# A change to a kernel

A Trainium2 kernel in raw Bass. Each change is traced through the code before it is run; then its result is given, and at the end why.

## The inputs

The reference program's inputs, by name, type and shape:

~~~text
L0_attn_x: float32 [2, 1024, 256]
L0_attn_Wq: float32 [256, 256]
L0_attn_bq: float32 [256]
L0_attn_Bq: float32 [16, 256]
L0_attn_Aq: float32 [256, 16]
L0_attn_Wk: float32 [256, 256]
L0_attn_bk: float32 [256]
L0_attn_Bk: float32 [16, 256]
L0_attn_Ak: float32 [256, 16]
L0_attn_Wv: float32 [256, 256]
L0_attn_bv: float32 [256]
L0_attn_Bv: float32 [16, 256]
L0_attn_Av: float32 [256, 16]
L0_attn_Wo: float32 [256, 256]
L0_attn_bo: float32 [256]
L0_attn_Bo: float32 [16, 256]
L0_attn_Ao: float32 [256, 16]
L0_ffn_W_q: float32 [256, 128]
L0_ffn_keys: float32 [2, 64, 64]
L0_ffn_down_embed: float32 [512, 256]
L0_ffn_up_embed: float32 [512, 256]
L0_ffn_gate_w: float32 [256, 1024]
L0_ffn_up_w: float32 [256, 1024]
L0_ffn_down_w: float32 [1024, 256]
~~~

## The kernel

This version passes the check below. Parts that the changes do not touch are left out, as marked.

~~~python
from contextlib import ExitStack
import concourse.bass as bass
from concourse import mybir
F32 = mybir.dt.float32
F32R = mybir.dt.float32r
ALU = mybir.AluOpType
ACT = mybir.ActivationFunctionType
AXIS_X = mybir.AxisListType.X
ds = bass.ds
P = 128
BATCH, SEQ, DIM = 2, 1024, 256
TOKENS = BATCH * SEQ
KT = DIM // P
TILES = TOKENS // P
JT = SEQ // P
CHUNK = 512
# ... lines 17 to 21 left out
INTER, EXPERTS, KEYS, RETRIEVAL, TOP = 1024, 512, 64, 128, 8
# ... lines 23 to 25 left out
UNITS = FT + ET
EPS = 1e-5
HALF_INTER = INTER // 2
def product3(pe, out, w, x):
    last = len(w) - 1
# ... lines 31 to 46 left out
class Norm:
    def __init__(self, name, sem, space, halves):
# ... lines 49 to 52 left out
        self.hi_done, self.lo_done = sem(f"{name}_hi_done"), sem(f"{name}_lo_done")
    def across(self, part, j):
        return part[:, :, :, j * P:(j + 1) * P]
    def along(self, part, t):
        return part[:, :, :, :].rearrange("p k b s -> p k (b s)")[:, :, t * P:(t + 2) * P]
    def tokens(self, c):
        hi = self.xhi[:, :, :, :].rearrange("p k b s -> p k (b s)")
        lo = self.xlo[:, :, :, :].rearrange("p k b s -> p k (b s)")
        at = slice(c * CHUNK, (c + 1) * CHUNK)
        return [(hi[:, k, at], lo[:, k, at]) for k in range(KT)]
# ... lines 63 to 66 left out
def variances_on_vector(v, n, stats, some, batch):
# ... lines 68 to 72 left out
    v.tensor_tensor(work[1], even_mean, odd_mean, ALU.subtract).then_inc(n.var_done, 1)
# ... lines 74 to 85 left out
def normalize_on_vector(v, n, x_sb, q, tiles, batch):
# ... lines 87 to 89 left out
    for i, t in enumerate(tiles):
        v.tensor_scalar(n.xn[:, q % 2, i, :], x_sb[:, t, :], n.mean[:, t:t + 1], n.rstd[:, t:t + 1],
                        ALU.subtract, ALU.mult).then_inc(n.xn_done, 1)
# ... lines 93 to 100 left out
    return bank.rearrange("p (k i s) -> p k i s", k=KT, i=PAIR_TILES)
def by_features(bank):
    return bank.rearrange("p (k s) -> p k s", k=KT)
class FfnWeights:
# ... lines 105 to 111 stand in the diff
        self.late = [[block.rearrange("p (i x) -> p i x", i=JT // 2) for block in pair]
                     for pair in (blocks[4:6], blocks[6:8])]
# ... lines 114 to 121 stand in the diff
        return self.late[1][i // (JT // 2)][:, i % (JT // 2), :]
    def stand(self, early, middle, late):
        wide = {"gate0": early[0], "up0": early[1], "gate1": middle[0], "up1": middle[1]}
        self.raw = {piece: at.rearrange("p (k f) -> p k f", k=KT) for piece, at in wide.items()}
        self.raw |= {f"late{i}": late[i % 2] for i in range(JT)}
    def views(self, piece):
        if piece.startswith("late"):
            i = int(piece[4:])
            return self.late_hi(i), self.late_lo(i)
        w, half = piece[:-1], int(piece[-1])
        at = slice(half * HALF_INTER, (half + 1) * HALF_INTER)
        return self.hi[w][:, :, at], self.lo[w][:, :, at]
    def fetch(self, sp, dram, piece, raw):
        if not piece.startswith("late"):
            w, half = piece[:-1], int(piece[-1])
            source = dram[w].rearrange("(k p) f -> p k f", p=P)[:, :, half * HALF_INTER:(half + 1) * HALF_INTER]
        else:
            i = int(piece[4:])
            if i in (4, 5):
                source = dram["down_embed"].rearrange("(k p) f -> p k f", p=P)[:, i - 4, :]
            else:
                name, first = ("down", 2 * i) if i < 4 else ("up_embed", 2 * (i - 6))
                raw = raw.rearrange("p (f d) -> p f d", d=DIM)
                source = dram[name].rearrange("(f p) d -> p f d", p=P)[:, first:first + 2, :]
        return sp.dma_start(raw, source)
    def load(self, sp, dram, piece):
# ... lines 148 to 169 stand in the diff
    def subtract(self, engine, piece):
        hi, lo = self.views(piece)
        engine.wait_ge(self.hi_done, self.PIECES.index(piece) + 1)
        done = self.lo_done_on_vector if piece == self.ON_VECTOR else self.lo_done
        engine.tensor_tensor(lo, self.raw[piece], hi.bitcast(F32), ALU.subtract).then_inc(done, 1)
    def order_on_gpsimd(self, piece):
        return [p for p in self.PIECES if p != self.ON_VECTOR].index(piece)
    def wait_split(self, pe, piece):
        if piece == self.ON_VECTOR:
            pe.wait_ge(self.lo_done_on_vector, 1)
        else:
            pe.wait_ge(self.lo_done, self.order_on_gpsimd(piece) + 1)
class RawProjections:
    def __init__(self, nc, scope, sem, space):
        flat = space[:, :, :, :].rearrange("p a j d -> p (a j d)")
        self.whole, self.lora_b, self.lora_a = {}, {}, {}
        for i, p in enumerate("qkv"):
# ... lines 187 to 190 left out
        self.hi = {p: scope.enter_context(nc.sbuf_tensor(f"w{p}_hi", [P, KT, DIM], F32R)) for p in "qkv"}
        self.lo = {p: scope.enter_context(nc.sbuf_tensor(f"w{p}_lo", [P, KT, DIM], F32R)) for p in "qkv"}
        self.raw_in = sem("proj_weights_in")
        self.update_ready, self.whole_done = sem("proj_update_ready"), sem("proj_whole_done")
        self.hi_done, self.lo_done = sem("proj_w_hi_done"), sem("proj_w_lo_done")
    def load(self, sp, dram):
        for p in "qkv":
            sp.dma_start(self.whole[p], dram[f"w{p}_t"].rearrange("(k p) o -> p k o", p=P)
                         ).then_inc(self.raw_in, 16)
            sp.dma_start(self.lora_b[p], dram[f"lora_b{p}"]).then_inc(self.raw_in, 16)
            sp.dma_start(self.lora_a[p], dram[f"lora_a{p}_t"]).then_inc(self.raw_in, 16)
# ... lines 202 to 214 left out
    def round_on_scalar(self, act, i):
        p = "qkv"[i]
        act.wait_ge(self.whole_done, i + 1)
        act.activation(self.hi[p][:, :, :], self.whole[p], ACT.Copy).then_inc(self.hi_done, 1)
    def subtract_on_gpsimd(self, pool, i):
        p = "qkv"[i]
        pool.wait_ge(self.hi_done, i + 1)
        pool.tensor_tensor(self.lo[p][:, :, :], self.whole[p], self.hi[p][:, :, :].bitcast(F32), ALU.subtract
                           ).then_inc(self.lo_done, 1)
    def split(self, p, at):
        return [(self.hi[p][:, k, at], self.lo[p][:, k, at]) for k in range(KT)]
class OutputProjection:
# ... lines 227 to 235 left out
    def load(self, sp, dram):
        sp.dma_start(self.w[:, :, :], dram["wo_t"].rearrange("(k p) o -> p k o", p=P)).then_inc(self.raw_in, 16)
        sp.dma_start(self.lora_b[:, :], dram["lora_bo"]).then_inc(self.raw_in, 16)
        sp.dma_start(self.lora_a[:, :], dram["lora_ao_t"]).then_inc(self.raw_in, 16)
# ... lines 240 to 280 left out
def ffn_block(nc, block, sem_of, dram, keep, weights, layer, norm, raw=None, proj=None, attn=None):
# ... lines 282 to 286 left out
    PIECES = weights.PIECES
    with ExitStack() as scope:
        def sb(n, shape, dt=F32):
            return scope.enter_context(nc.sbuf_tensor(f"{name}_{n}", shape, dt))
        def sem(n):
            return sem_of(f"{name}_{n}")
        def psum(n):
            return scope.enter_context(nc.psum_tensor(f"{name}_{n}", [P, 2, CHUNK], F32))
        n = norm
        hi, lo = weights.hi, weights.lo
# ... lines 297 to 306 left out
        mix = sb("mix", [P, 2, 2, EXPERTS])
# ... lines 308 to 327 left out
        weights.stand([sums[:, i, :, :, :].rearrange("p h a b -> p (h a b)") for i in range(2)],
                      [mix[:, i, :, :].rearrange("p h e -> p (h e)") for i in range(2)],
# ... lines 330 to 339 left out
        def tiles_of(j):
            return j, JT + j
        def route_base(c):
            return c * UNITS - 4 if c else 0
        def step_beside(u, steps):
            for c in range(CHUNKS):
                if u - route_base(c) in steps:
                    return c, steps.index(u - route_base(c))
# ... lines 348 to 361 left out
        def post_step(u, at):
            c, place = divmod(u, UNITS)
            if first and c and 0 <= place - at < 2:
                return JT + 2 * (c - 1) + place - at
            return None
        def post_tile(q):
            return 2 * (q - JT)
        @block.sync
        def _(sp):
            if first:
                sp.dma_start(wq_rows, dram["retrieval_t"].rearrange("(h d) x -> d h x", h=2)
                             ).then_inc(wq_in, 16)
                sp.dma_start(keys_sb, dram["keys"].rearrange("t d k -> d t k")).then_inc(keys_in, 16)
                x_tiles = dram["x"].rearrange("(t p) d -> p t d", p=P)
# ... lines 376 to 380 left out
                for piece in PIECES[:6]:
                    weights.load(sp, dram, piece)
                load_x(1)
                load_x(3)
                raw.load(sp, dram)
# ... lines 386 to 391 stand in the diff
                out_tiles = dram["out"].rearrange("(t p) d -> p t d", p=P)
                for c in range(CHUNKS):
                    sp.wait_ge(x_updated, (c + 1) * CT)
# ... lines 395 to 398 left out
        def _(pe):
            def turn(q):
                if 2 <= q < 6:
                    pe.wait_ge(n.lo_done, q - 1)
                elif q >= 6:
                    u = next(u for u in range(UNITS_ALL) if TURN_AT.get(u) == q or post_step(u, POST_TURN) == q)
                    pe.wait_ge(hidden_done, u - 1)
                turn_on_tensor(pe, n, q, turn_bank(q), ident[:, :])
            def rows_product(j):
# ... lines 408 to 410 left out
                if j >= EARLY_PAIRS:
                    pe.wait_ge(n.lo_done, j + 1)
                w = KEYS * 2
                for i in range(PAIR_TILES):
                    for k in range(KT):
                        rows = pe.matmul(rows_bank(j)[:, i * w:(i + 1) * w], full[:, j % 2, k, i, :],
                                         keep["route_w"][:, k, i, :, :].rearrange("p h k -> p (h k)"),
                                         start=(k == 0), stop=(k == KT - 1))
                rows.then_inc(rows_done, 1)
            def gate_weight(m):
                if m < FT:
                    at = slice(m * P, (m + 1) * P)
                    return [(hi["gate"][:, k, at], lo["gate"][:, k, at]) for k in range(KT)]
                at = slice((m - FT) * P, (m - FT + 1) * P)
                return [(weights.late_hi(4 + k)[:, at], weights.late_lo(4 + k)[:, at]) for k in range(KT)]
            def up_weight(m):
                at = slice(m * P, (m + 1) * P)
                return [(hi["up"][:, k, at], lo["up"][:, k, at]) for k in range(KT)]
            def up_bank_free(u):
# ... lines 430 to 434 left out
                elif c == 1:
                    pe.wait_ge(rows_out, JT - 1 + m)
                elif first:
                    pe.wait_ge(n.lo_done, JT + 2 * (c - 2) + m + 1)
                else:
                    pe.wait_ge(hidden_done, u - 4)
            def mix_bank_free(u):
# ... lines 442 to 446 left out
                elif c == 0:
# ... lines 448 to 452 left out
            def unit(u):
                c, m = divmod(u, UNITS)
                tokens = n.tokens(c)
                if u >= 2:
                    pe.wait_ge(gated_done, u - 1)
# ... lines 458 to 464 stand in the diff
                    elif m == FT // 2:
                        weights.wait_split(pe, "gate1")
                    elif m == FT:
                        weights.wait_split(pe, "late5")
                if c == 1 and m == 0:
                    pe.wait_ge(n.lo_done, JT)
                product3(pe, gate_ps[:, u % 2, :], gate_weight(m), tokens).then_inc(gate_ready, 1)
                if m < FT:
                    if first and c == 0 and m == 0:
                        weights.wait_split(pe, "up0")
                    elif first and c == 0 and m == FT // 2:
                        weights.wait_split(pe, "up1")
# ... lines 477 to 481 left out
                for jh in range(4):
                    turned = pe.transpose(mix_ps[:, e % 2, jh * P:(jh + 1) * P],
                                          mix[:, jh // 2, jh % 2, e * P:(e + 1) * P], ident[:, :])
                turned.then_inc(mix_turned, 1)
            def down(u):
                c, m = divmod(u, UNITS)
                piece = (m if m < FT else m - FT + 12) // 2
                if first and c == 0 and m % 2 == 0:
                    weights.wait_split(pe, f"late{piece}")
# ... lines 491 to 493 left out
                for k in range(KT):
                    at = slice(m % 2 * DIM + k * P, m % 2 * DIM + (k + 1) * P)
                    w_hi, w_lo = weights.late_hi(piece)[:, at], weights.late_lo(piece)[:, at]
# ... lines 497 to 510 left out
            pe.wait_ge(keep["ident_done"], 2)
# ... lines 512 to 522 left out
            else:
                pe.wait_ge(attention_done, 2 * GROUPS)
# ... lines 525 to 566 left out
            if first:
                for m in range(2):
                    if m == 0:
                        pe.wait_ge(hidden_done, (CHUNKS - 1) * UNITS + FT)
                        pe.wait_ge(n.lo_done, JT + 2 * (CHUNKS - 1))
# ... lines 572 to 580 left out
        def _(act):
            def high_parts(q):
                act.wait_ge(n.turned, q + 1)
                if q >= JT:
                    act.activation(n.along(n.xhi, post_tile(q)), by_features(turn_bank(q)), ACT.Copy
                                   ).then_inc(n.hi_done, 1)
# ... lines 587 to 589 left out
                act.activation(full[:, q % 2, :, :, :], by_halves(turn_bank(q)), ACT.Copy).then_inc(full_done, 1)
                act.activation(n.across(n.xhi, q), by_halves(turn_bank(q)), ACT.Copy).then_inc(n.hi_done, 1)
            def routes_out(j):
                act.wait_ge(rows_done, j + 1)
                act.activation(routes[:, j, :, :, :],
                               rows_bank(j)[:, 0:4 * KEYS].rearrange("p (b h k) -> p b h k", b=2, h=2),
                               ACT.Copy).then_inc(rows_out, 1)
# ... lines 597 to 605 left out
            def round_hidden(u):
# ... lines 607 to 609 left out
                act.activation(hidden_hi[:, u % SPLIT_RING, :], hidden[:, u % HIDDEN_RING, :], ACT.Copy
                               ).then_inc(hidden_hi_done, 1)
            def copy_out(c):
# ... lines 613 to 615 left out
                for k in range(KT):
                    act.activation(out_rows[:, k, :], out_ps[:, k, :], ACT.Copy).then_inc(out_copied, 1)
            if first:
                act.wait_ge(folded, 1)
                act.activation(keep["route_w"][:, :, :, :, :].rearrange("p k t h y -> p (k t h y)"), gate_ps[:, 0, :],
                               ACT.Copy).then_inc(fold_out, 1)
            else:
                by_tile = attn["out"][:, :, :, :].rearrange("p (f b) j d -> p f (b j) d", f=KT)
                act.wait_ge(attention_done, 2 * GROUPS)
                def output(i):
                    if i < TILES:
                        project.gather_on_scalar(act, i, by_tile[:, :, i % 2 * JT + i // 2, :])
# ... lines 628 to 632 left out
            if first:
                weights.round_on_scalar(act, PIECES[0])
            for j in range(1, EARLY_PAIRS):
# ... lines 636 to 639 left out
                if first:
                    weights.round_on_scalar(act, PIECES[j])
# ... lines 642 to 646 left out
            for u in range(UNITS_ALL):
# ... lines 648 to 652 left out
                if first and u in SPLIT_AT:
                    weights.round_on_scalar(act, PIECES[SPLIT_AT[u]])
# ... lines 655 to 660 left out
                if first and LORA_AT + 1 <= u < LORA_AT + 4:
                    raw.round_on_scalar(act, u - LORA_AT - 1)
                if u % UNITS == 1 and u > UNITS:
# ... lines 664 to 669 stand in the diff
            if first:
                proj.round_on_scalar(act, 2, gate_ps[:, 0, :])
                proj.round_on_scalar(act, 3, gate_ps[:, 1, :])
        @block.gpsimd
        def _(pool):
            def split(piece):
                weights.subtract(pool, piece)
            def expert_grid(c, jp):
# ... lines 678 to 680 left out
                for h in range(2):
                    row = row_exp[:, jp, h, :].unsqueeze(2).broadcast_to([P, GRID_ROWS, KEYS])
                    col = expo[:, jp, 1, h, :].unsqueeze(1).broadcast_to([P, GRID_ROWS, KEYS])
                    pool.tensor_tensor(mix[:, jp, h, :].rearrange("p (a b) -> p a b", b=KEYS), row, col, ALU.mult
                                       ).then_inc(grid_done, 1)
            def clip(c, jp):
                j = 2 * c + jp
                pool.wait_ge(blended, (j + 1) * 2)
                pool.tensor_tensor(outside[:, jp, :], ones[:, :], inside[:, jp, :], ALU.subtract
                                   ).then_inc(ones_set, 1)
                pool.wait_ge(ones_set, j + 2)
                pool.tensor_tensor(mix[:, jp, :, EXPERTS - 1], mix[:, jp, :, EXPERTS - 1], outside[:, jp, :], ALU.add
                                   ).then_inc(clip_done, 1)
            if first:
                pool.memset(ident[:, :], 0.0).then_inc(ident_zero, 1)
                pool.memset(keep["minus_half"][:, :], -0.5).then_inc(keep["ident_done"], 1)
                pool.wait_ge(ident_zero, 1)
                pool.affine_select(out=ident[:, :], in_=ident[:, :], compare_op=ALU.not_equal, fill=1.0, base=0,
                                   pattern=[[-1, P]], channel_multiplier=1).then_inc(keep["ident_done"], 1)
                pool.wait_ge(keep["ident_done"], 2)
            if not first:
                pool.wait_ge(attention_done, 2 * GROUPS)
            pool.memset(ones[:, :], 1.0).then_inc(ones_set, 1)
            power = keep["minus_half"][:, :]
            deviations_on_gpsimd(pool, n, power, lambda a: tiles_across(a, 0), 0)
            if first:
                split("gate0")
                split("late0")
            deviations_on_gpsimd(pool, n, power, lambda a: tiles_across(a, 1), 1)
            if first:
                split("gate1")
            for u in range(UNITS_ALL):
                if first and u == 1:
                    split("up1")
                if first and 2 <= u < 9:
                    split(f"late{u - 1}")
# ... lines 717 to 726 left out
        def _(v):
            stats = keep["stats"]
            def statistics(t):
                v.bn_stats(stats[:, t, :], x_sb[:, t, :]).then_inc(keep["stats_done"], 1)
            def low_parts(q):
                v.wait_ge(n.hi_done, q + 1)
# ... lines 733 to 737 left out
                v.tensor_tensor(lo_part, turned, hi_part.bitcast(F32), ALU.subtract).then_inc(n.lo_done, 1)
# ... lines 739 to 751 left out
            def score_keys(c, jp):
                j = 2 * c + jp
                v.wait_ge(rows_out, j + 1)
                if first and j == 0:
                    v.wait_ge(weights.lo_done, weights.order_on_gpsimd("gate0") + 1)
# ... lines 757 to 765 left out
                v.tensor_tensor(expo[:, jp, :, :, :].rearrange("p b h k -> p (b h) k"),
                                r(c, jp).rearrange("p b h k -> p (b h) k"),
                                best[:, jp, :, :, 0:1].rearrange("p b h o -> p (b h) o").broadcast_to([P, 4, KEYS]),
                                ALU.subtract).then_inc(scored, 1)
            def score_pairs(c, jp):
# ... lines 771 to 776 left out
                v.tensor_tensor(top_exp[:, jp, :, :], top[:, jp, :, :],
                                top[:, jp, :, 0:1].broadcast_to([P, 2, TOP]), ALU.subtract).then_inc(scored, 1)
# ... lines 779 to 840 left out
            if first:
# ... lines 842 to 848 left out
                v.wait_ge(keep["stats_done"], counted)
            else:
# ... lines 851 to 864 left out
                v.wait_ge(keep["stats_done"], counted)
# ... lines 866 to 883 left out
            v.wait_ge(keep["stats_done"], counted + TILES // 2)
# ... lines 885 to 887 left out
            for u in range(UNITS_ALL):
# ... lines 889 to 897 left out
                if first and u >= UNITS and u % UNITS == POST_VAR:
                    c = u // UNITS - 1
                    v.wait_ge(keep["stats_done"], TILES + (c + 1) * CT)
# ... lines 901 to 915 left out
SLOTS = 4
GROUPS = SLOTS * KT * BATCH
HALF = SEQ // 2
# ... lines 919 to 931 left out
class Projections:
    def __init__(self, sb, sem, raw, norm, blocks, v_rows):
        self.raw, self.norm, self.v_rows = raw, norm, v_rows
        by_features = [block.rearrange("p (k s) -> p k s", k=KT) for block in blocks]
        self.hi = {"q": by_features[0::4], "k": by_features[1::4]}
        self.lo = {"q": by_features[2::4], "k": by_features[3::4]}
        self.bias = {p: sb(f"bias_{p}", [P, KT], F32) for p in "qk"}
        self.bias_in = sem("proj_bias_in")
        self.ready, self.hi_done, self.lo_done = sem("proj_ready"), sem("proj_hi_done"), sem("proj_lo_done")
# ... lines 941 to 947 left out
        at = slice(c % 2 * CHUNK, (c % 2 + 1) * CHUNK)
        return self.hi[p][c // 2][:, f, at], self.lo[p][c // 2][:, f, at]
    def load_biases(self, sp, dram):
        for p in "qk":
            sp.dma_start(self.bias[p][:, :], dram[f"b{p}_columns"]).then_inc(self.bias_in, 16)
    def product_on_tensor(self, pe, m, bank):
        p, f, c = self.what(m)
        if m == 0:
            pe.wait_ge(self.raw.lo_done, 3)
        pe.wait_ge(self.norm.lo_done, JT + 2 * (c + 1))
        product3(pe, bank, self.raw.split(p, slice(f * P, (f + 1) * P)), self.norm.tokens(c)).then_inc(self.ready, 1)
    def round_on_scalar(self, act, m, bank):
# ... lines 960 to 963 left out
        act.activation(self.halves(m)[0], bank, ACT.Identity, bias=self.bias[p][:, f:f + 1]).then_inc(self.hi_done, 1)
    def low_on_vector(self, v, m, bank):
        p, f, _ = self.what(m)
        hi, lo = self.halves(m)
        if m == 0:
            v.wait_ge(self.bias_in, 32)
        v.wait_ge(self.hi_done, m + 1)
        v.scalar_tensor_tensor(out=lo, in0=bank, scalar=self.bias[p][:, f:f + 1], in1=hi.bitcast(F32),
                               op0=ALU.add, op1=ALU.subtract).then_inc(self.lo_done, 1)
    def value_rows_on_tensor(self, pe, t, bank):
        at = slice(t % CT * P, (t % CT + 1) * P)
        for k, (x_hi, x_lo) in enumerate(self.norm.tokens(t // CT)):
            w_hi, w_lo = self.raw.hi["v"][:, k, :], self.raw.lo["v"][:, k, :]
# ... lines 977 to 981 left out
    def copy_rows_on_scalar(self, act, r, bank):
        if r == 0:
            act.wait_ge(self.raw.lo_done, 3)
        act.wait_ge(self.rows_done, 2 * r + 2)
        b, j = divmod(2 * r, JT)
        act.activation(self.v_rows[:, :, b, j:j + 2, :].rearrange("p f j x -> p j f x"),
                       bank.rearrange("p (j f x) -> p j f x", j=2, f=KT), ACT.Copy).then_inc(self.rows_out, 1)
class Stacks:
# ... lines 990 to 992 left out
    def load_part(self, queue, proj, g, p, i):
        stack, hi, lo = {"q": self.q, "k": self.k}[p], proj.hi[p][batch_of(g)], proj.lo[p][batch_of(g)]
        part = {"q": (hi, hi, lo), "k": (hi, lo, hi)}[p][i]
        for j in range(2):
            row, at = j * TILE_ROWS + i * HD, (g % SLOTS * 2 + j) * HD
            queue.dma_start(stack[row:row + HD, :].bitcast(F32),
                            part[at:at + HD, features_of(g), :].bitcast(F32)).then_inc(self.loaded, 16)
    def load(self, queue, proj, g, only="qk"):
# ... lines 1001 to 1003 left out
def attention_block(nc, block, sem, dram, keep, attn, proj, norm, halves, weights):
    KEY_TILES = SEQ // P
    STRIP = 32
    PAIRS = 2 * KEY_TILES
    SCORES = KEY_TILES * 2 * 2
    EARLY = 6
# ... lines 1010 to 1017 stand in the diff
    def out_turn_element(g):
        return element(g + 1, 4 * OUT_TURN_AT) - 1 if g < GROUPS - 1 else element(g, SCORES - 1) + 1
    def max_turn_element(g):
        return element(g - 1, 4 * MAX_TURN_AT) - 1 if g else 0
    def drained(n):
        return n + 1 - sum(out_turn_element(g) <= n for g in range(GROUPS))
    def probs_out(g, kt):
        return drained(element(g, 4 * kt + 3))
    OUT_TURNS = {out_turn_element(g): g for g in range(GROUPS)}
    with ExitStack() as scope:
        def sb(n, shape, dt):
            return scope.enter_context(nc.sbuf_tensor(n, shape, dt))
        def psum(n, shape, dt):
            return scope.enter_context(nc.psum_tensor(n, shape, dt))
        spaces = [(sb(f"q_stack{s}", [P, SEQ], F32R)[:, :], sb(f"k_stack{s}", [P, SEQ], F32R)[:, :])
                  for s in range(2)]
        spaces += [(halves[0][:, k, 0, :], halves[1][:, k, 0, :]) for k in range(KT)]
        stacks = [Stacks(sem, space, s) for s, space in enumerate(spaces)]
# ... lines 1036 to 1042 stand in the diff
        one_rows = sb("one_rows", [KEY_TILES, P], F32)
        mixed = sb("mixed_t", [P, HALF], F32)
        inverse = sb("inverse_sum", [P, KEY_TILES // 2, 4], F32)
        bias_o, bias_v = sb("bias_o", [P, DIM], F32), sb("bias_v", [P, DIM], F32)
        front_ps = psum("front_ps", [P, RING + 1, HALF], F32)
        score_ps, mixed_ps = front_ps[:, 0:RING, :], front_ps[:, RING, :]
        max_ps = psum("max_ps", [P, 2, 2, HALF], F32)
        stacks_in = [stack.loaded for stack in stacks]
        max_in = [sem(f"max_in{s}") for s in range(SLOTS)]
        ones_set, ones_in = sem("ones_set"), [sem(f"ones_in{s}") for s in range(SLOTS)]
        v_set = sem("v_set")
        values_in = sem("values_in")
        pair_scored, pair_max = sem("pair_scored"), sem("pair_max")
# ... lines 1056 to 1062 stand in the diff
        FRONT = [("product", m) for m in range(10)] + [("turn", 0), ("turn", 1), ("product", 10), ("product", 11)]
        FRONT += [("rows", r) for r in range(4)] + [("product", m) for m in range(12, QK)]
        FRONT += [("rows", r) for r in range(4, JT)]
# ... lines 1066 to 1074 stand in the diff
        @block.sync
        def _(sp):
            def load_maxima(g):
                sp.wait_ge(ring_out, drained(max_turn_element(g)))
                for j in range(2):
                    row = j * TILE_ROWS + SHIFT_ROW
                    sp.dma_start(q_stack[g % SLOTS][row:row + 1, :].rearrange("o (t q) -> o t q", q=P).bitcast(F32),
                                 max_rows[j * KEY_TILES:(j + 1) * KEY_TILES, g % 2, :].bitcast(F32)
# ... lines 1083 to 1088 left out
            sp.wait_ge(proj.lo_done, 4)
# ... lines 1090 to 1093 left out
            sp.dma_start(bias_o[:, :], dram["bo"].partition_broadcast(P)).then_inc(bias_in, 16)
            sp.dma_start(bias_v[:, :], dram["bv"].partition_broadcast(P)).then_inc(bias_in, 16)
            load_ones(1)
            load_maxima(0)
            sp.wait_ge(proj.rows_done, JT)
# ... lines 1099 to 1101 left out
            for g in range(GROUPS - 1):
                load_maxima(g + 1)
                if g + SLOTS < GROUPS:
                    sp.wait_ge(ring_in, element(g, SCORES - 1) + 1)
                    stacks[g % SLOTS].load(sp, proj, g + SLOTS)
# ... lines 1107 to 1113 stand in the diff
            pool.memset(one_rows[:, :], 1.0).then_inc(ones_set, 1)
            for s in range(SLOTS):
                pool.memset(values[s][:, :, :, :], 0.0).then_inc(v_set, 1)
                pool.wait_ge(v_set, 2 * s + 1)
                pool.memset(values[s][:, :, :, HD:HD + 1], 1.0).then_inc(v_set, 1)
            pool.wait_ge(v_set, 2 * SLOTS)
            def load_values(g):
                s = g % SLOTS
                if g >= SLOTS:
                    pool.wait_ge(probs_used, (g - SLOTS + 1) * KEY_TILES)
                if g == 0:
                    pool.wait_ge(bias_in, 32)
                pool.wait_ge(proj.rows_out, (batch_of(g) + 1) * JT // 2)
                at = features_of(g) * P + s * 2 * HD
                bias = bias_v[:, at:at + 2 * HD].rearrange("p (h d) -> p h d", d=HD)
                pool.tensor_tensor(values[s][:, :, :, 0:HD],
                                   attn["out"][:, space_of(g), :, s * 2 * HD:(s + 1) * 2 * HD]
                                   .rearrange("p j (h d) -> p j h d", d=HD),
                                   bias.unsqueeze(1).broadcast_to([P, KEY_TILES, 2, HD]), ALU.add
# ... lines 1133 to 1135 left out
            def add_bias(c):
                at = slice(c * CT, (c + 1) * CT)
                pool.tensor_tensor(keep["x"][:, at, :], keep["x"][:, at, :],
                                   bias_o[:, :].unsqueeze(1).broadcast_to([P, CT, DIM]), ALU.add
                                   ).then_inc(x_biased, 1)
            for g in range(GROUPS):
                if g + SLOTS < GROUPS:
# ... lines 1143 to 1150 stand in the diff
            def max_pair(g, m, j):
                qt, half, s = m // 2, m % 2, g % SLOTS
                rows = slice(j * TILE_ROWS, j * TILE_ROWS + STACK_ROWS)
                return pe.matmul(max_ps[:, m % 2, j, :], q_stack[s][rows, qt * P:(qt + 1) * P],
                                 k_stack[s][rows, half * HALF:(half + 1) * HALF], start=True, stop=True)
            def max_scores(g, m):
                if m == 0:
                    pe.wait_ge(stacks_in[g % SLOTS], (g // SLOTS + 1) * STACK_DMAS * 16)
                if g * PAIRS + m >= 2:
                    pe.wait_ge(pair_max, g * PAIRS + m - 1)
                max_pair(g, m, 1)
                max_pair(g, m, 0).then_inc(pair_scored, 1)
            def ring_slot(n):
                if n - RING in OUT_TURNS:
                    pe.wait_ge(group_out, 2 * OUT_TURNS[n - RING] + 2)
                elif n >= RING:
                    pe.wait_ge(ring_out, drained(n - RING))
                else:
                    pe.wait_ge(proj.rows_out, TILES // 2 - RING - 1 + n + 1)
                return score_ps[:, n % RING, :]
            def turn_group_max(g):
                out = ring_slot(max_turn_element(g))
                pe.wait_ge(group_max, g + 1)
                pe.transpose(out[0:PAIRS, 0:P], maximum[:, g % 2, :, :].rearrange("p j t -> p (j t)"), ident
# ... lines 1175 to 1181 stand in the diff
            def score(g, i):
                kt, half, j, s = i // 4, i // 2 % 2, i % 2, g % SLOTS
                rows = slice(j * TILE_ROWS, j * TILE_ROWS + SHIFT_ROW + 1)
                out = ring_slot(element(g, i))
                if i == 0:
                    pe.wait_ge(max_in[s], (g // SLOTS + 1) * 32)
                    if g < SLOTS:
                        pe.wait_ge(ones_in[s], 32)
# ... lines 1190 to 1202 stand in the diff
                        strip = (j * 2 + half) * STRIP
                        columns = slice(half * HALF + at, half * HALF + at + HALF // 2)
                        mm = pe.matmul(mixed_ps[strip:strip + STRIP, at:at + HALF // 2], values[g % SLOTS][:, kt, j, :],
                                       probs[:, (g * KEY_TILES + kt) % PROBS, j, columns],
# ... lines 1207 to 1212 stand in the diff
                    max_scores(g + 1 + later, m)
            def product(m):
                if m < 12:
                    pe.wait_ge(proj.lo_done, m - 3 if m < 10 else m - 1)
                else:
                    pe.wait_ge(proj.rows_out, m - 11)
                proj.product_on_tensor(pe, m, front_bank("product", m))
            def value_rows(t):
                r = t // 2
                if t % 2 == 0 and r < 2:
                    pe.wait_ge(norm.lo_done, JT + 2 * LAST + r + 1)
                elif t % 2 == 0:
                    pe.wait_ge(proj.lo_done, 9 + r)
# ... lines 1226 to 1228 left out
            for q in range(2):
                pe.wait_ge(proj.lo_done, 7 + q)
                turn_on_tensor(pe, norm, JT + 2 * LAST + q, front_bank("turn", q), ident)
            for i in range(2):
                max_scores(0, i)
                product(10 + i)
            for t in range(JT):
                max_scores(0, 2 + t)
                value_rows(t)
            for i in range(4):
                max_scores(0, 10 + i)
                product(12 + i)
            for i in range(2):
                max_scores(0, 14 + i)
                value_rows(JT + i)
            for m in range(EARLY):
                max_scores(1, m)
# ... lines 1246 to 1249 left out
            for g in range(GROUPS):
                for kt in range(KEY_TILES):
                    if kt == OUT_TURN_AT and g:
                        turn_out(g - 1)
                    if kt == MAX_TURN_AT and g < GROUPS - 1:
                        turn_group_max(g + 1)
                    score(g, 4 * kt)
                    ahead(g, 2 * kt)
                    score(g, 4 * kt + 1)
                    if g or kt:
                        mix(*divmod(g * KEY_TILES + kt - 1, KEY_TILES), 0)
                    score(g, 4 * kt + 2)
                    ahead(g, 2 * kt + 1)
                    score(g, 4 * kt + 3)
                    if g or kt:
                        mix(*divmod(g * KEY_TILES + kt - 1, KEY_TILES), 1)
            mix(GROUPS - 1, KEY_TILES - 1, 0)
            mix(GROUPS - 1, KEY_TILES - 1, 1)
            turn_out(GROUPS - 1)
        @block.scalar
        def _(act):
            def negate_maxima(g):
# ... lines 1272 to 1275 left out
                act.activation(max_rows[:, g % 2, :], score_ps[0:PAIRS, n % RING, 0:P], ACT.Copy, scale=-1.0
                               ).then_inc(ring_out, 1)
            def exponential(g, i):
                kt, half, j = i // 4, i // 2 % 2, i % 2
                n, tile = element(g, i), g * KEY_TILES + kt
                if i % 4 == 0 and tile >= PROBS:
                    act.wait_ge(probs_used, tile - PROBS + 1)
# ... lines 1283 to 1291 stand in the diff
                act.wait_ge(norm.turned, JT + 2 * LAST + q + 1)
                act.activation(norm.along(norm.xhi, LAST * CT + 2 * q), by_features(front_bank("turn", q)), ACT.Copy
                               ).then_inc(norm.hi_done, 1)
            def value_rows(r):
                proj.copy_rows_on_scalar(act, r, front_bank("rows", r))
            for m in range(PROJECTED, 10):
                rounded(m)
                if m < PROJECTED + 3:
                    act.wait_ge(proj.lo_done, 4)
# ... lines 1301 to 1305 left out
            for r in range(JT // 2):
# ... lines 1307 to 1309 left out
            for r in range(JT // 2, JT - 2):
                value_rows(r)
            negate_maxima(0)
            for r in range(JT - 2, JT):
                value_rows(r)
            for g in range(GROUPS):
# ... lines 1316 to 1331 stand in the diff
                v.wait_ge(pair_scored, g * PAIRS + m + 1)
                if m == 0 and g >= 2:
                    v.wait_ge(group_max, g - 1)
# ... lines 1335 to 1342 left out
            def write_out(g):
                n, s = out_turn_element(g), g % SLOTS
                turned = score_ps[:, n % RING, :].rearrange("p (t a b) -> p t a b", t=KEY_TILES // 2, a=4)
# ... lines 1346 to 1350 left out
                for j in range(2):
                    at = s * 2 * HD + j * HD
                    v.tensor_tensor(
# ... lines 1354 to 1356 left out
                        .broadcast_to([P, 2, KEY_TILES // 2, HD]),
# ... lines 1358 to 1360 left out
            def last_rows(q):
                t = LAST * CT + 2 * q
                normalize_on_vector(v, norm, keep["x"], JT + 2 * LAST + q, (t, t + 1), 2 + LAST)
            v.wait_ge(keep["stats_done"], 2 * TILES)
            variances_on_vector(v, norm, keep["stats"], lambda a: tiles_along(a, LAST), 2 + LAST)
# ... lines 1366 to 1371 left out
            for q in range(2):
                t = LAST * CT + 2 * q
                v.wait_ge(norm.hi_done, JT + 2 * LAST + q + 1)
                v.tensor_tensor(norm.along(norm.xlo, t), by_features(front_bank("turn", q)),
                                norm.along(norm.xhi, t).bitcast(F32), ALU.subtract).then_inc(norm.lo_done, 1)
            for g in range(GROUPS):
# ... lines 1378 to 1386 left out
            write_out(GROUPS - 2)
            write_out(GROUPS - 1)
def macaron(nc, dram):
    with ExitStack() as outer:
        def sb(name, shape, dt):
            return outer.enter_context(nc.sbuf_tensor(name, shape, dt))
        def sem(name):
            return outer.enter_context(nc.semaphore(name))
        keep = {
# ... lines 1396 to 1403 left out
        attn = {"ident": keep["ident"][:, :], "out": sb("attn_out", [P, KT * BATCH, JT, P], F32),
                "x_biased": sem("x_biased"), "group_out": sem("group_out")}
        blocks = [sb(f"block{i}", [P, KT * SEQ], F32R)[:, :] for i in range(2 * 4)]
        weights = FfnWeights(sem, blocks)
        halves = [sb(f"ffn_x{i}", [P, KT, BATCH, SEQ], F32R) for i in ("hi", "lo")]
# ... lines 1409 to 1412 left out
        with ExitStack() as scope:
            def part(name, shape, dt):
                return scope.enter_context(nc.sbuf_tensor(name, shape, dt))
            raw = RawProjections(nc, scope, sem, attn["out"])
            proj = Projections(part, sem, raw, norm, blocks, v_rows)
            attn["value_rows_done"] = proj.rows_done
            ffn_block(nc, block, sem, dram, keep, weights, 0, norm, raw=raw, proj=proj)
            attention_block(nc, block, sem, dram, keep, attn, proj, norm, halves, weights)
        ffn_block(nc, block, sem, dram, keep, weights, 1, Norm("norm1", sem, space, halves), attn=attn)
def kernel(L0_attn_x, L0_attn_Wq, L0_attn_bq, L0_attn_Bq, L0_attn_Aq, L0_attn_Wk, L0_attn_bk, L0_attn_Bk,
# ... lines 1423 to 1440 left out
        if p in "qk":
            laid[f"b{p}_columns"] = np.asarray(b).reshape(KT, P).T
    arrays, dram = {}, {}
# ... lines 1444 to 1449 stand in the diff
    return np.asarray(r.results[0]["out"]).reshape(BATCH, SEQ, DIM)
~~~

## The check

Each version is built for the chip and then run in the instruction-level simulator with its race detector on. The run must end, and the outputs must be finite and agree with the reference within bounds. A version can fail by a data race, a semaphore race, a deadlock, NaN or inf, wrong values, a read of memory that it has not written, or a refusal by the build. The simulator fills memory that was never written with NaN and refuses most reads of bytes that still belong to an earlier tile.

## Change 1, to the kernel above

~~~diff
--- before.py
+++ after.py
@@ -105,7 +105,6 @@
     PARTS = ("gate", "up")
     PIECES = ("gate0", "up0", "late0", "gate1", "up1") + tuple(f"late{i}" for i in range(1, JT))
     ON_VECTOR = "up0"
-    AGAIN = ("gate0", "gate1", "up0", "up1") + tuple(f"late{i}" for i in range(JT))
     def __init__(self, sem, blocks):
         wide = [block.rearrange("p (k f) -> p k f", k=KT) for block in blocks[0:4]]
         self.hi, self.lo = {"gate": wide[0], "up": wide[1]}, {"gate": wide[2], "up": wide[3]}
@@ -114,8 +113,8 @@
         self.raw_in = {piece: sem(f"ffn_{piece}_in") for piece in self.PIECES}
         self.hi_done, self.lo_done = sem("ffn_weights_hi"), sem("ffn_weights_lo")
         self.lo_done_on_vector = sem("ffn_weights_lo_on_vector")
-        self.again_in = [sem(f"again_in{i}") for i in range(2)]
-        self.again_hi, self.again_lo = sem("again_hi"), sem("again_lo")
+        self.blocks = blocks
+        self.kept, self.again_in = sem("ffn_weights_kept"), sem("ffn_weights_again_in")
     def late_hi(self, i):
         return self.late[0][i // (JT // 2)][:, i % (JT // 2), :]
     def late_lo(self, i):
@@ -148,22 +147,16 @@
         if piece.startswith("late") and int(piece[4:]) >= 2:
             sp.wait_ge(self.lo_done, self.order_on_gpsimd(f"late{int(piece[4:]) - 2}") + 1)
         self.fetch(sp, dram, piece, self.raw[piece]).then_inc(self.raw_in[piece], 16)
-    def raw_again(self, i, places):
-        place = places[:, i % 2, :]
-        if self.AGAIN[i].startswith("late"):
-            return place[:, 0:CHUNK]
-        return place.rearrange("p (k f) -> p k f", k=KT)
-    def load_again(self, sp, dram, i, places):
-        if i >= 2:
-            sp.wait_ge(self.again_lo, i - 1)
-        self.fetch(sp, dram, self.AGAIN[i], self.raw_again(i, places)).then_inc(self.again_in[i % 2], 16)
-    def round_again(self, act, i, places):
-        act.wait_ge(self.again_in[i % 2], (i // 2 + 1) * 16)
-        act.activation(self.views(self.AGAIN[i])[0], self.raw_again(i, places), ACT.Copy).then_inc(self.again_hi, 1)
-    def subtract_again(self, pool, i, places):
-        hi, lo = self.views(self.AGAIN[i])
-        pool.wait_ge(self.again_hi, i + 1)
-        pool.tensor_tensor(lo, self.raw_again(i, places), hi.bitcast(F32), ALU.subtract).then_inc(self.again_lo, 1)
+    def keep(self, sp, scratch):
+        sp.wait_ge(self.hi_done, len(self.PIECES))
+        sp.wait_ge(self.lo_done, len(self.PIECES) - 1)
+        sp.wait_ge(self.lo_done_on_vector, 1)
+        for i, part in enumerate(self.blocks):
+            sp.dma_start(scratch[i], part.bitcast(F32)).then_inc(self.kept, 16)
+    def wait_kept(self, engine):
+        engine.wait_ge(self.kept, len(self.blocks) * 16)
+    def load_again(self, sp, scratch, i):
+        sp.dma_start(self.blocks[i].bitcast(F32), scratch[i]).then_inc(self.again_in, 16)
     def round_on_scalar(self, act, piece):
         act.wait_ge(self.raw_in[piece], 16)
         act.activation(self.views(piece)[0], self.raw[piece], ACT.Copy).then_inc(self.hi_done, 1)
@@ -386,6 +379,7 @@
                 for piece in PIECES[6:]:
                     weights.load(sp, dram, piece)
                 proj.load_biases(sp, dram)
+                weights.keep(sp, dram["split_weights"])
             else:
                 sp.wait_ge(attn["value_rows_done"], TILES)
                 project.load(sp, dram)
@@ -458,7 +452,7 @@
                 if c == 0 and m == 0:
                     pe.wait_ge(n.lo_done, EARLY_PAIRS)
                     if not first:
-                        pe.wait_ge(weights.again_lo, len(weights.AGAIN))
+                        pe.wait_ge(weights.again_in, len(weights.blocks) * 16)
                 if first and c == 0:
                     if m == 0:
                         weights.wait_split(pe, "gate0")
@@ -664,6 +658,7 @@
                     copy_out(u // UNITS - 1)
             round_hidden(UNITS_ALL - 1)
             if first:
+                weights.wait_kept(act)
                 proj.round_on_scalar(act, 0, up_ps[:, 0, :])
                 proj.round_on_scalar(act, 1, up_ps[:, 1, :])
             copy_out(CHUNKS - 1)
@@ -1010,8 +1005,7 @@
     RING, PROBS = 3, 2
     OUT_TURN_AT, MAX_TURN_AT = 2, 6
     WRITE_OUT_BEFORE = 2 * OUT_TURN_AT + EARLY
-    COPY_AFTER = 3
-    AGAIN_AT = 4
+    COPY_AFTER = (1, 3)
     def element(g, i):
         first = 1 if g == 0 else 34 * g
         return first + i + (g > 0 and i >= 4 * OUT_TURN_AT) + (g < GROUPS - 1 and i >= 4 * MAX_TURN_AT)
@@ -1036,7 +1030,6 @@
         q_stack, k_stack = [stack.q for stack in stacks], [stack.k for stack in stacks]
         values = [sb(f"values{s}", [P, KEY_TILES, 2, STRIP], F32) for s in range(SLOTS)]
         probs = sb("probs", [P, PROBS, 2, SEQ], F32)
-        again = sb("weights_again", [P, 2, KT * HALF_INTER], F32)
         maxima = sb("maxima", [P, 2, KEY_TILES, 2, 2], F32)
         maximum = sb("maximum", [P, 2, 2, KEY_TILES], F32)
         max_rows = sb("max_rows", [PAIRS, 2, P], F32R)
@@ -1056,7 +1049,7 @@
         group_max = sem("group_max")
         ring_in, ring_out = sem("ring_in"), sem("ring_out")
         probs_used = sem("probs_used")
-        mixed_out = sem("mixed_out")
+        first_columns, mixed_out = sem("mixed_first_columns"), sem("mixed_out")
         inverted = sem("inverted")
         bias_in, x_biased = sem("biases_in"), attn["x_biased"]
         group_out = attn["group_out"]
@@ -1066,9 +1059,7 @@
         def front_bank(kind, i):
             return front_ps[:, (FRONT.index((kind, i)) + 2) % (RING + 1), :]
         def again_beside(g):
-            if 5 <= g < 9:
-                return range(g - 5, g - 4)
-            return range(2 * g - 20, 2 * g - 18) if 12 <= g < GROUPS else range(0)
+            return {5: (0,), 6: (1,), 7: (2,), 8: (3,), 12: (4,), 13: (5,), 14: (6,), 15: (7,)}.get(g, ())
         def wait_stacked(queue, b):
             for s in range(SLOTS):
                 queue.wait_ge(stacks_in[s], (b + 1) * KT * STACK_DMAS * 16)
@@ -1107,7 +1098,7 @@
                 for i in again_beside(g + 1):
                     if i in (0, 4):
                         wait_stacked(sp, i // 4)
-                    weights.load_again(sp, dram, i, again)
+                    weights.load_again(sp, dram["split_weights"], i)
         @block.gpsimd
         def _(pool):
             deviations_on_gpsimd(pool, norm, keep["minus_half"][:, :], lambda a: tiles_along(a, LAST), 2 + LAST)
@@ -1143,8 +1134,6 @@
                     load_values(g + SLOTS)
                 if g < CHUNKS:
                     add_bias(g)
-                for i in again_beside(g + 1):
-                    weights.subtract_again(pool, i, again)
         @block.tensor
         def _(pe):
             ident = attn["ident"]
@@ -1175,7 +1164,7 @@
                              ).then_inc(ring_in, 1)
             def turn_out(g):
                 out = ring_slot(out_turn_element(g))
-                pe.wait_ge(mixed_out, g + 1)
+                pe.wait_ge(mixed_out, 2 * g + 2)
                 for qt in range(KEY_TILES // 2):
                     turn = pe.transpose(out[:, qt * P:(qt + 1) * P], mixed[:, qt * P:(qt + 1) * P], ident)
                 turn.then_inc(ring_in, 1)
@@ -1190,13 +1179,13 @@
                 pe.matmul(out, k_stack[s][rows, kt * P:(kt + 1) * P], q_stack[s][rows, half * HALF:(half + 1) * HALF],
                           start=True, stop=True).then_inc(ring_in, 1)
             def mix(g, kt, part):
-                last = kt == KEY_TILES - 1 and part == 1
+                last = kt == KEY_TILES - 1
                 if part == 0:
                     pe.wait_ge(ring_out, probs_out(g, kt))
                     if kt == 0:
                         pe.wait_ge(values_in, g + 1)
-                        if g:
-                            pe.wait_ge(mixed_out, g)
+                if g and kt == 0:
+                    pe.wait_ge(mixed_out, 2 * g - 1 + part)
                 at = part * HALF // 2
                 for j in range(2):
                     for half in range(2):
@@ -1207,6 +1196,8 @@
                                        start=(kt == 0 and part == 0), stop=last, tile_position=(0, strip))
                 if part:
                     mm.then_inc(probs_used, 1)
+                elif last:
+                    mm.then_inc(first_columns, 1)
             def ahead(g, step):
                 later, m = divmod(step + EARLY, PAIRS)
                 if g + 1 + later < GROUPS:
@@ -1283,9 +1274,13 @@
                 act.wait_ge(ring_in, n + 1)
                 act.activation(probs[:, tile % PROBS, j, half * HALF:(half + 1) * HALF], score_ps[:, n % RING, :],
                                ACT.Exp, scale=SCORE_SCALE).then_inc(ring_out, 1)
-            def copy_mixed(g):
-                act.wait_ge(probs_used, (g + 1) * KEY_TILES)
-                act.activation(mixed[:, :], mixed_ps[:, :], ACT.Copy).then_inc(mixed_out, 1)
+            def copy_mixed(g, part):
+                if part == 0:
+                    act.wait_ge(first_columns, g + 1)
+                else:
+                    act.wait_ge(probs_used, (g + 1) * KEY_TILES)
+                at = slice(part * HALF // 2, (part + 1) * HALF // 2)
+                act.activation(mixed[:, at], mixed_ps[:, at], ACT.Copy).then_inc(mixed_out, 1)
             def rounded(m):
                 proj.round_on_scalar(act, m, front_bank("product", m))
             def high_parts(q):
@@ -1316,16 +1311,12 @@
                 for kt in range(KEY_TILES):
                     if kt == MAX_TURN_AT and g < GROUPS - 1:
                         negate_maxima(g + 1)
-                    if kt == AGAIN_AT:
-                        for i in again_beside(g):
-                            if i in (0, 4):
-                                wait_stacked(act, i // 4)
-                            weights.round_again(act, i, again)
                     for i in range(4 * kt, 4 * kt + 4):
                         exponential(g, i)
-                        if i == COPY_AFTER and g:
-                            copy_mixed(g - 1)
-            copy_mixed(GROUPS - 1)
+                        if i in COPY_AFTER and g:
+                            copy_mixed(g - 1, COPY_AFTER.index(i))
+            copy_mixed(GROUPS - 1, 0)
+            copy_mixed(GROUPS - 1, 1)
         @block.vector
         def _(v):
             def take_maxima(g, m):
@@ -1444,6 +1435,7 @@
     for name, a in laid.items():
         arrays[f"in_{name}"] = a = np.ascontiguousarray(a)
         dram[name] = nc.dram_tensor(f"in_{name}", a.shape, mybir.dt.from_np(a.dtype), kind="ExternalInput").ap()
+    dram["split_weights"] = nc.dram_tensor("split_weights", (2 * 4, P, KT * SEQ), F32).ap()
     dram["out"] = nc.dram_tensor("out", (TOKENS, DIM), F32, kind="ExternalOutput").ap()
     macaron(nc, dram)
     r = run_bass_kernel_spmd(nc, [arrays], core_ids=[0])
~~~

### Trace

1. The diff in order.
- FfnWeights: `AGAIN` and the old `again_*` semaphores go. `blocks`, `kept` and `again_in` come.
- `load_again`, `round_again` and `subtract_again` become `keep` (blocks to DRAM), `wait_kept` and a `load_again` (DRAM to block).
- FFN 0, SP: `weights.keep` after `load_biases`. FFN 1, PE: unit 0 waits `again_in` for 8 × 16 = 128.
- FFN 0, ACT: `wait_kept(act)` before `proj.round_on_scalar(act, 0, ...)`.
- Attention: `COPY_AFTER = (1, 3)`, the SBUF tensor `again` removed, semaphore `first_columns` added, `again_beside` remapped.
- SP's `load_again` takes the scratch; Pool's subtract and ACT's round are removed.
- PE: `turn_out` waits `2 * g + 2`; `mix` has new waits, a new `stop`, and an increment of `first_columns`.
- ACT: `copy_mixed(g, part)` copies half of PSUM `mixed_ps` and half of SBUF `mixed`.
- DRAM tensor `split_weights` of (8, 128, 2048) F32.

2. Does `keep` read finished blocks? `PIECES` has 5 + 7 = 12 entries. The waits are `hi_done` 12, `lo_done` 11 and `lo_done_on_vector` 1. Pool splits gate0, late0, gate1, up1 and late1 to late7, which is 11; up0 is the one on Vector. Blocks 0 to 3 each hold both halves of one wide part, 2 × 1024 columns. Blocks 4 to 7 each hold four late views of 512. Every byte is therefore written first. SP has already issued all the piece loads, so these waits depend on nothing behind them in SP's queue.

3. Can the projections overwrite a block while it is being saved? ACT runs `weights.wait_kept(act)`, 8 × 16 = 128, before the first `proj.round_on_scalar`. `low_on_vector` waits `self.hi_done` at `m + 1`, so Vector's writes follow ACT's. The only increments of `kept` are the eight DMAs, so 128 means that all have landed. Closed by `wait_kept`.

4. Is the scratch read back only after its write? SP's attention part starts with `sp.wait_ge(proj.lo_done, 4)`. That count needs Vector, which needs ACT past `wait_kept`, so the DRAM writes are complete. The operands are F32 on both sides through `bitcast`, so no cast is asked of an SP DMA.

5. Is block i free when reloaded? `by_features[0::4]` and its siblings give batch 0 blocks 0 to 3, and batch 1 blocks 4 to 7. Index 0 is loaded in SP's trip g = 4, after `wait_stacked(sp, 0)`, two loads per slot. Slot 0 already has group 8's load issued in that trip, so could its increments help meet the threshold? That load follows `ring_in` for group 4's last score, and PE had waited the full count for group 4's stack. Index 4 comes at g = 11, after group 15's load is issued, and waits for four loads on every slot. Indices 5 to 7 come at g = 12, 13 and 14. All eight are issued, `again_in` reaches 128, and layer 1's unit 0 waits for it. The reload closes.

6. Counts of `mixed_out`: each group now adds two. `turn_out(g)` wants 2g + 2, both halves of group g. `mix(g, 0, 0)` wants 2g − 1, the first half of group g − 1, and `mix(g, 0, 1)` wants 2g, the second half. For g = 1 these are 1 and 2; for g = 15 they are 29 and 30. The counts agree with the halves.

7. Could SBUF `mixed` be overwritten before `turn_out(g - 1)` reads it? `copy_mixed(g, 0)` waits `first_columns` at g + 1, raised by `mix(g, 7, 0)`. PE issues that in group g + 1, after `turn_out(g - 1)` at kt 2 of group g. The Trainium skill's TensorE page says that matmuls complete in program order, so the transposes are done.

8. Is there a cycle at a group boundary? PE at kt = 0 of group g issues score 0, score 1, `mix(g-1, 7, 0)`, score 2, score 3, `mix(g-1, 7, 1)`. ACT issues exp 0, exp 1, copy part 0, exp 2, exp 3, copy part 1. Copy part 0 needs only `mix(g-1, 7, 0)`, and copy part 1 only `mix(g-1, 7, 1)`. `mix(g, 0, 0)` at kt = 1 needs exp 3, and `mix(g, 0, 1)` needs copy part 1. Everything points backwards; no deadlock.

9. Which PSUM bank do the two halves use? `front_ps` is [128, 4, 512] F32, 2 KiB per slot, and `mixed_ps` is `front_ps[:, RING, :]`, one bank. Columns 0 to 255 and 256 to 511 are the two halves of that bank. Each half is written on all four 32-partition strips, and each copy reads all 128 partitions. The Trainium skill's PSUM page states that a TensorE write and a ScalarE read in one bank and quadrant collide even at disjoint columns, so the accesses must be ordered per bank.

10. Is `mix(g, 7, 1)` ordered against `copy_mixed(g, 0)`? Take g = 0. ACT's copy of columns 0 to 255 waits `first_columns >= 1`, given by `mix(0, 7, 0)`, and stands after exp(1, 1). PE then runs scores (1, 2) and (1, 3). The latter's ring slot needs `drained(n - 3)`, which is exp(1, 0), ahead of the copy on ACT. `mix(0, 7, 1)` has kt = 7, so `if g and kt == 0` gives it no `mixed_out` wait, and its `probs_out` wait applies only to part 0. PE can thus write columns 256 to 511 while ACT reads columns 0 to 255. Nothing orders the two.

11. The second place: `mix(1, 0, 0)` waits `ring_out` for exp(1, 3) and `mixed_out >= 1`. ACT issues copy part 1 of group 0 directly after exp(1, 3), and reads columns 256 to 511. PE is released by that same exponential and writes columns 0 to 255 of the bank with `start=True`. The flag clears bits and not data, so the values survive by that rule, but the bank is touched by both engines unordered. The old code had `copy_mixed` wait for all of `probs_used` and the next `mix` wait for the whole copy; both orders are gone. This repeats at each of the 15 boundaries.

12. Remaining: `stop=last` now falls on part 0 as well; by the PSUM page `last_mm` has no effect and the bits persist, so part 1 still accumulates. Removing `again` frees 8 KiB per partition.

13. Forecast: the weight saving and reloading hold together. The half-bank copies leave TensorE writes and ScalarE reads of one PSUM bank with no ordering, at two places per boundary, and the second is released by almost the same event. A race reported on that bank is the expected first failure, ahead of any wrong value.

Verdict before the run: it fails with a data race (chance of passing: 7 in 100).

### Result

The version failed with a data race.

~~~text
PsumBankConflict: PSUM bank conflict (core 0): Activation READ(front_ps) and the earlier PE WRITE(front_ps) both use PSUM bank 3, partitions 0-31, and nothing orders them: the earlier instruction is PE instruction #1345 and engine Activation is only synchronized with PE instructions through #1340.
Prior Instruction I-3580 :  PE Matmult out=[dt.float32@front_ps_set+1792:[[2048, 32], [1, 256]]] in=[dt.float32@probs_set+2304:[[4096, 128], [1, 256]], dt.float32@values0_set+448:[[512, 128], [1, 32]]] start_tensor_calc=False stop_tensor_calc=True tile_size=(128, 32) tile_position=(0, 0) 
Current Instruction I-6612 : ACT Activation wait:S[mixed_first_columns]>=1 out=[dt.float32@mixed_t_set:[[512, 128], [1, 256]]] in=[dt.float32@front_ps_set+1536:[[2048, 128], [1, 256]], 0, 1, 0] func=ActivationFunctionType.Copy  update:S[mixed_out]++1
~~~

## Trying a fix

Step 10 found this: PE #1345, columns 256 to 511 of `front_ps` bank 3 (+1792), is `mix(0, 7, 1)`; Activation's copy from +1536 knows PE only through #1340. Step 11 names the other place. Both need a whole-bank wait; eight banks leave none spare.

~~~diff
--- before.py
+++ after.py
@@ -1185,6 +1185,8 @@
                     if kt == 0:
                         pe.wait_ge(values_in, g + 1)
-                if g and kt == 0:
-                    pe.wait_ge(mixed_out, 2 * g - 1 + part)
+                if g and kt == 0 and part == 0:
+                    pe.wait_ge(mixed_out, 2 * g)
+                if last and part:
+                    pe.wait_ge(mixed_out, 2 * g + 1)
                 at = part * HALF // 2
                 for j in range(2):
~~~

`mix(g, 7, 1)` now follows the first half copy of group g, and the next group's first `mix` follows the second. Copy part 0 stands before exp 2 and needs only `mix(g, 7, 0)`, so no wait closes a cycle; after group 15 the counts 31 and 32 are reached likewise. The remaining risk is a fault hidden behind this one, in the block reload or the `stop` on part 0, which only left-out lines or the run can settle. Chance of passing: 82 in 100.

The patched version stopped with an error in the simulator.

~~~text
RuntimeError: I-3581: start=False matmul into front_ps outside an open accumulation group in that PSUM bank (none started, already stopped, or the data belongs to another group): missing start=True?
~~~

### A second try, on top of the first

The first fault is gone, and the `stop` it hid now shows. The added wait likely shifts I-3580 by one, so I-3581 is the first matmul of `mix(0, 7, 1)`. With `last = kt == KEY_TILES - 1`, `mix(0, 7, 0)` has already stopped the group in that bank, and part 1 follows with `start=False`. A new `start=True` would clear the bits and lose seven tiles' sums. Both halves are thus one group, to be stopped by part 1. The repair stops it there and lets both half copies read the closed group, after `probs_used`. The copy then no longer stands between the parts, so the wait for 2g + 1 must go, as it would close a cycle, and `first_columns` has no use left. The wait for 2g stays.

~~~diff
--- before.py
+++ after.py
@@ -1050,5 +1050,5 @@
         ring_in, ring_out = sem("ring_in"), sem("ring_out")
         probs_used = sem("probs_used")
-        first_columns, mixed_out = sem("mixed_first_columns"), sem("mixed_out")
+        mixed_out = sem("mixed_out")
         inverted = sem("inverted")
         bias_in, x_biased = sem("biases_in"), attn["x_biased"]
@@ -1180,5 +1180,5 @@
                           start=True, stop=True).then_inc(ring_in, 1)
             def mix(g, kt, part):
-                last = kt == KEY_TILES - 1
+                last = kt == KEY_TILES - 1 and part == 1
                 if part == 0:
                     pe.wait_ge(ring_out, probs_out(g, kt))
@@ -1187,6 +1187,4 @@
                 if g and kt == 0 and part == 0:
                     pe.wait_ge(mixed_out, 2 * g)
-                if last and part:
-                    pe.wait_ge(mixed_out, 2 * g + 1)
                 at = part * HALF // 2
                 for j in range(2):
@@ -1199,6 +1197,4 @@
                 if part:
                     mm.then_inc(probs_used, 1)
-                elif last:
-                    mm.then_inc(first_columns, 1)
             def ahead(g, step):
                 later, m = divmod(step + EARLY, PAIRS)
@@ -1278,8 +1274,5 @@
                                ACT.Exp, scale=SCORE_SCALE).then_inc(ring_out, 1)
             def copy_mixed(g, part):
-                if part == 0:
-                    act.wait_ge(first_columns, g + 1)
-                else:
-                    act.wait_ge(probs_used, (g + 1) * KEY_TILES)
+                act.wait_ge(probs_used, (g + 1) * KEY_TILES)
                 at = slice(part * HALF // 2, (part + 1) * HALF // 2)
                 act.activation(mixed[:, at], mixed_ps[:, at], ACT.Copy).then_inc(mixed_out, 1)
~~~

One group per bank is opened by `mix(g, 0, 0)`, stopped by `mix(g, 7, 1)` and read only then. The new risk is a cycle: copy part 0 stands after exp 1 and now needs score 3 of the next group, whose ring slot needs only exp 0, so none closes. The next `mix` waits for both copies at 2g. The weight reload has not yet been reached by a run and remains the main doubt. Chance of passing: 84 in 100.

The patched version passed the check.

The run confirms the patched version in the simulator; it was not run on a chip. The patch cures the fault: whole-bank order returns at both places. It gives up the early copy of the first half, which now waits for part 1, while the two half copies and the weight reload stay. That is more order than the race asks for: the PSUM page allows a synchronised read of a partial sum, so the first try's waits with the `stop` on part 1 alone would also order the two engines. No run shows whether the simulator accepts that read of an open group. No run tested the wait at `2 * g` or the restored `stop` alone. No other printed place needs mending.

## Why change 1 failed

The deciding rule is on the Trainium skill's PSUM page: two engines may not touch one bank and quadrant unordered, even at disjoint columns. Before the change, `copy_mixed` waited for part 1 through `probs_used`, and `mix` at kt 0 waited for the one whole copy.

The second fault has another rule. In this kernel the simulator accepts a `start=False` matmul only in an accumulation group that is still open in its bank, and a `stop` on part 0 closes the group for part 1 too. The PSUM page gives `last_mm` no effect on the chip, so this refusal is the check's own and would not by itself spoil a sum there.

A run on a chip would be harmed by the first fault if the accesses overlap: the PSUM page gives `PSUM_COLLISION`, status 1004 and wrong read data (not run).

The trace in hindsight. The forecast of a data race was right, and step 10 decided it. Step 12 is right about the flag on the chip but missed that the simulator refuses part 1 after the `stop` on part 0; the race hid this. Step 7 is false in one case: "PE issues that in group g + 1" fails for g = 15, where `mix(GROUPS - 1, KEY_TILES - 1, 0)` follows the group loop; its conclusion holds. The first race therefore also stands there, against `copy_mixed(GROUPS - 1, 0)`, making 16 occurrences, not run separately. The second place, step 11, follows from the code, but no run reported it. Step 5 leans on left-out lines of `Stacks.load`. The patched version leaves the save and reload of blocks as the change wrote them and passes, which supports steps 2 to 5 for the simulator alone.

To carry over. When a copy out of PSUM is split by columns so that it can start while matmuls fill the rest, check whether the halves share a bank and quadrant; if they do, each engine's access must still be ordered against the other's in that bank and quadrant, whatever the columns. For the simulator, where both halves are one group and the later part follows with `start=False`, as here, the accumulation group must also stay open until the last matmul of either half.
